# A change to a kernel

A Trainium2 kernel in raw Bass. Each change is traced through the code before it is run; then its result is given, and at the end why.

## The kernel

This version passes the check below. Parts that the changes do not touch are left out, as marked.

~~~python
from contextlib import ExitStack
import concourse.bass as bass
from concourse import mybir
F32 = mybir.dt.float32
F32R = mybir.dt.float32r
BF16 = mybir.dt.bfloat16
F8 = mybir.dt.float8e4
I8 = mybir.dt.int8
I32 = mybir.dt.int32
ALU = mybir.AluOpType
ACT = mybir.ActivationFunctionType
AX = mybir.AxisListType
P = 128
def gat_ffn(nc, x, adj_t, w_seq, a1, a2, w_out, b_out, proj, c1, win1, wout1_t, c2, win2, wout2_t, out):
    N, D = x.shape
    DH = a1.shape[0]
    H = D // DH
    T = N // P
    KD = D // P
    E, R = c1.shape
    KR = R // P
    O = win2.shape[0] - 1
    KO = O // P
    C = 4
    CT = N // C
# ... lines 26 to 46 left out
    s1_dram = nc.dram_tensor("s1_rows", [H, N], F32, kind="Internal").ap()
    with ExitStack() as ctx:
        def sem(name):
            return ctx.enter_context(nc.semaphore(name))
# ... lines 51 to 53 left out
        at = [SBUF_FIRST]
# ... lines 55 to 81 left out
        s1_bc = [place(f"s1_bc{i}", [P, N]) for i in range(2)]
# ... lines 83 to 92 left out
        SIGNS_AT = SETUP_AT
# ... lines 94 to 98 left out
        s1_t = place("s1_t", [H, N], F32, SIGNS_AT + 4 * KD * D)
        adj_stage = place("adj_stage", [P, 2, N], F32, MASKS_AT)
        wa_prod = place("wa_prod", [P, 2, KD, D], F32, S1_AT)
        at[0] = VALS_AT
# ... lines 103 to 106 left out
        at[0] = WEIGHTED_AT
        w_seq_hi = place("w_seq_hi", [P, KD, D], F32R)
        w_seq_lo = place("w_seq_lo", [P, KD, D], F32R)
        at[0] = SMALL_AT
# ... lines 111 to 119 left out
        HALF = KR * CT
        xn2_lo = place("xn2_lo", [P, KD, CT], F32R, ROWS_AT)
        z1_pre = place("z1_pre", [P, C, KR, CT], F32, ROWS_AT + 2 * 4 * HALF)
# ... lines 123 to 126 left out
        at[0] = SEQ_AT
# ... lines 128 to 135 left out
        ones = place("ones", [1, P], F32R)
        wout2_hi = place("wout2_hi", [P, KR, D], F32R, W_OUT_AT)
        wout2_lo = place("wout2_lo", [P, KR, D], F32R, W_OUT_AT + 4 * KR * D)
        proj_sb = place("proj_sb", [P, KD, E])
        proj_hl = place("proj_hl", [P, KD, 2, E], F32R)
        k_int = place("k_int", [P, E], I32)
        k_row = place("k_row", [P, E])
        inv_k = place("inv_k", [P, E])
# ... lines 144 to 146 left out
        col_all.update(rstd=col_all["std"], max=col_all["mean"], support=col_all["sum"], tau=col_all["var"])
        bias1 = place("bias1", [P, KR])
        bias2 = place("bias2", [P, KR])
        c_raw = place("c_raw", [3 * E, 2, R])
        assert at[0] <= EDGES_AT
        at[0] = EDGES_AT
# ... lines 153 to 159 left out
        a_all = place("a_all", [P, T, 3 * E], F32R)
        u_sb = place("u_sb", [P, T, E])
        keep = place("keep", [P, T - T // C, E])
        c_hl = place("c_hl", [3 * E, 2, R], F32R)
# ... lines 164 to 172 left out
        xn2_hi = place("xn2_hi", [P, KD, CT], F32R)
        ENT_TILES = (range(0, T // C), range(T // C, T))
        ENT_AT_BYTE = (ROWS_AT + 5 * 4 * HALF, WORK_AT + 4 * KR * CT)
        ent, col = [], []
        for part, tiles in enumerate(ENT_TILES):
            e = {}
            for i, n in enumerate(("z", "sq", "rest", "sorted", "cum", "mean", "msq", "root", "tau", "pick")):
                e[n] = place(f"ent{part}_{n}", [P, len(tiles), E], F32, ENT_AT_BYTE[part] + 4 * E * len(tiles) * i)
# ... lines 181 to 184 left out
        a_col = place("a_col", [P, T // C, 3 * E], F32, W_OUT_AT + 8 * KD * D + 4 * CT)
        gate2 = place("gate2", [P, KR, CT], F32, STAGE_AT)
        out_rows = place("out_rows", [P, 2, D], F32, STAGE_AT + 4 * KR * CT)
        at[0] = WORK_AT
        z_tmp = place("z_tmp", [P, KR, CT])
        z2_hi = place("z2_hi", [P, KR, CT], F32R)
        z2_lo = place("z2_lo", [P, KR, CT], F32R)
        h_full = [place(f"h_full{i}", [P, CT]) for i in range(2)]
        hr_hi = [place(f"hr_hi{i}", [P, CT], F32R) for i in range(HR)]
        hr_lo = [place(f"hr_lo{i}", [P, CT], F32R) for i in range(HR)]
        a_t = place("a_t", [3 * E, CT], F32R, W_OUT_AT + 8 * KD * D)
# ... lines 196 to 204 left out
        W_OUT_PIECES = len(pieces)
        pieces.append((win1[0:D, :].rearrange("(k p) n -> p k n", p=P), flat_kn(win1_hi[:]), flat_kn(win1_lo[:])))
        WIN1_PIECES = len(pieces)
        for half in range(O // PIECE):
            for k in range(KR):
                o = slice(half * PIECE, (half + 1) * PIECE)
                pieces.append((wout1_v[:, k, o], wout1_hi[:, k, o], wout1_lo[:, k, o]))
        WOUT1_PIECES = len(pieces)
        for k in range(0, KO, PIECE // R):
            o = slice(k, k + PIECE // R)
# ... lines 215 to 225 left out
        s1_saved = sem("s1_saved")
        s1_in = [sem(f"s1_in{i}") for i in range(2)]
# ... lines 228 to 237 left out
        wa_ready = sem("wa_ready")
# ... lines 239 to 244 left out
        s1_turned = sem("s1_turned")
        s1_t_ready = sem("s1_t_ready")
        proj_done = sem("proj_done")
        seq_ready = sem("seq_ready")
        s12_ready = sem("s12_ready")
        edges_ready = sem("edges_ready")
        smax_ready = sem("smax_ready")
        guard_ready = sem("guard_ready")
        shifted_ready = sem("shifted_ready")
        weights_ready = sem("weights_ready")
        signs_act = sem("signs_act")
        signs_dve = sem("signs_dve")
        neg_cut = sem("neg_cut")
        pos_dve = sem("pos_dve")
        pos_pool = sem("pos_pool")
        bank_passed = sem("bank_passed")
        weighted_ready = sem("weighted_ready")
        vals_ready = sem("vals_ready")
        pe_passed_waits = sem("pe_passed_waits")
        sp_passed_waits = sem("sp_passed_waits")
        bank_free = sem("bank_free")
        scale_ready = sem("scale_ready")
        scaled_ready = sem("scaled_ready")
        head_done = sem("head_done")
        piece_in = [sem(f"piece_in{i}") for i in range(2)]
# ... lines 270 to 275 stand in the diff
        h_hi_ready = sem("h_hi_ready")
        h_lo_ready = sem("h_lo_ready")
        y_done = sem("y_done")
        y_low_ready = sem("y_low_ready")
        y_exp_ready = sem("y_exp_ready")
        x_plus_ready = sem("x_plus_ready")
        x2_ready = sem("x2_ready")
        stats2_ready = sem("stats2_ready")
        mean_var2_ready = sem("mean_var2_ready")
        var2_ready = sem("var2_ready")
        std2_ready = sem("std2_ready")
        rstd2_ready = sem("rstd2_ready")
        xn2_ready = sem("xn2_ready")
        xn2_turned = sem("xn2_turned")
        xn2_hi_ready = sem("xn2_hi_ready")
        xn2_lo_ready = sem("xn2_lo_ready")
        u_done = sem("u_done")
        u_ready = sem("u_ready")
        z1_pre_done = sem("z1_pre_done")
        z1_pre_ready = sem("z1_pre_ready")
        k_ready = sem("k_ready")
        ent_step = sem("ent_step")
        var_ready = sem("var_ready")
        var_std_ready = sem("var_std_ready")
        delta_ready = sem("delta_ready")
# ... lines 301 to 319 left out
        o_done = sem("o_done")
        o_ready = sem("o_ready")
        x_view = x.rearrange("(t p) d -> p t d", p=P)
        adj_view = adj_t.rearrange("(t p) n -> t p n", p=P)
        out_view = out.rearrange("(t p) d -> t p d", p=P)
        TQ = T // 4
        block = ctx.enter_context(nc.Block())
        @block.sync
        def _(sp):
            for i in range(2):
                sp.sem_inc(out_saved[i], 16)
            def load_x(q):
                sp.dma_start(x_rows[:, q * TQ:(q + 1) * TQ, :], x_view[:, q * TQ:(q + 1) * TQ, :]).then_inc(x_in[q], 16)
            load_x(0)
            sp.dma_start(w_seq_sb[:], w_seq.rearrange("(k p) n -> p k n", p=P)).then_inc(w_seq_in, 16)
            sp.dma_start(a12[:, 0, :], a1.partition_broadcast(P)).then_inc(a_in, 16)
            sp.dma_start(a12[:, 1, :], a2.partition_broadcast(P)).then_inc(a_in, 16)
            load_x(1)
            load_x(2)
            for i in range(2):
                sp.dma_start(adj_stage[:, i, :], adj_view[i]).then_inc(adj_in[i], 16)
            load_x(3)
            with sp.Fori(1, T // 2) as tp:
                for i in range(2):
                    sp.wait_ge(edges_ready, 2 * tp + i - 1)
                    sp.sem_inc(sp_passed_waits)
                    sp.dma_start(adj_stage[:, i, :], adj_view[bass.ds(2 * tp + i, 1)].rearrange("a p n -> (a p) n"))\
                        .then_inc(adj_in[i], 16)
            for q in range(C):
                sp.wait_ge(s1_t_ready, q + 1)
                sp.dma_start(s1_dram[:, q * CT:(q + 1) * CT], s1_t[:, q * CT:(q + 1) * CT]).then_inc(s1_saved, 16)
            sp.wait_ge(s1_saved, 16 * C)
            sp.wait_ge(wa_ready, 2)
            def load_s1(h, i):
                sp.dma_start(s1_bc[i][:], s1_dram[bass.ds(h, 1), :].rearrange("a n -> (a n)").partition_broadcast(P))\
                    .then_inc(s1_in[i], 16)
            load_s1(0, 0)
            load_s1(1, 1)
            with sp.Fori(1, H // 2) as hp:
                for i in range(2):
                    sp.wait_ge(neg_cut, SIGNS + T * (2 * hp + i - 1))
                    sp.sem_inc(sp_passed_waits)
                    load_s1(2 * hp + i, i)
            def load_piece(n):
                if n >= 2:
                    sp.wait_ge(w_lo_ready, n - 1)
                src, slot = pieces[n][0], stage_of(n)
                if len(src.shape) == 3:
                    slot = slot.rearrange("p (k n) -> p k n", k=src.shape[1])
                sp.dma_start(slot, src).then_inc(piece_in[n % 2], 16)
            sp.wait_ge(vals_ready, H)
            for n in range(W_OUT_PIECES):
                load_piece(n)
            sp.dma_start(proj_sb[:], proj.rearrange("(k p) n -> p k n", p=P)).then_inc(small_in, 16)
            for k in range(KR):
                sp.dma_start(bias1[:, k:k + 1], win1[D:D + 1, k * P:(k + 1) * P].rearrange("a p -> p a")).then_inc(small_in, 16)
                sp.dma_start(bias2[:, k:k + 1], win2[O:O + 1, k * P:(k + 1) * P].rearrange("a p -> p a")).then_inc(small_in, 16)
            sp.wait_ge(neg_cut, SIGNS + T * H)
            sp.wait_ge(pos_dve, N_PDVE * H)
            sp.wait_ge(pos_pool, N_POOL * H)
            for q in range(2):
                sp.dma_start(x2[:, q * TQ:(q + 1) * TQ, :], x_view[:, q * TQ:(q + 1) * TQ, :]).then_inc(x2_in[q], 16)
            sp.wait_ge(head_done, ONE + H)
            def load_hidden(tp):
                for i in range(2):
                    if tp > 0:
                        sp.wait_ge(h_turned, 2 * tp + i - 1)
                    sp.dma_start(hq[i][:], hidden[:, 2 * tp + i, :]).then_inc(hq_in[i], 16)
            load_hidden(0)
            for s in range(3):
                sp.dma_start(c_raw[s * E:(s + 1) * E, 0, :], c1).then_inc(small_in, 16)
                sp.dma_start(c_raw[s * E:(s + 1) * E, 1, :], c2).then_inc(small_in, 16)
            load_piece(W_OUT_PIECES)
            load_piece(W_OUT_PIECES + 1)
            n = W_OUT_PIECES + 2
            for tp in range(1, T // 2):
# ... lines 396 to 400 left out
                elif tp // 2 + 1 < 4:
                    q = tp // 2 + 1
                    sp.dma_start(x2[:, q * TQ:(q + 1) * TQ, :], x_view[:, q * TQ:(q + 1) * TQ, :]).then_inc(x2_in[q], 16)
            for n in range(n, len(pieces)):
                load_piece(n)
            with sp.Fori(0, T // 2) as tp:
                for i in range(2):
                    sp.wait_ge(o_ready, ONE + 2 * tp + i + 1)
                    sp.sem_inc(sp_passed_waits)
                    sp.dma_start(out_view[bass.ds(2 * tp + i, 1)].rearrange("a p n -> (a p) n"), out_rows[:, i, :])\
                        .then_inc(out_saved[i], 16)
            for i in range(2):
                sp.wait_ge(out_saved[i], 16 + 16 * T // 2)
        TPC = T // C
        SMALL_LOADS = 16 * (1 + 2 * KR + 6)
# ... lines 416 to 427 left out
        def _(pool):
# ... lines 429 to 438 left out
            def cut_pos(h, j):
# ... lines 440 to 445 left out
                nc.gpsimd.tensor_tensor(m[:, 1, :].bitcast(I32), edges[:, j, :].bitcast(I32), m[:, 0, :].bitcast(I32),
                                        ALU.subtract).then_inc(pos_pool, 1)
# ... lines 448 to 462 left out
            def lo_piece(n):
                pool.wait_ge(w_hi_ready, n + 1)
                nc.gpsimd.tensor_tensor(pieces[n][2], stage_of(n), pieces[n][1].bitcast(F32), ALU.subtract)\
                    .then_inc(w_lo_ready, 1)
            def head(h, is_last):
                if not is_last:
                    weigh(h + 1)
                for j in range(AHEAD, T):
                    cut_pos(h, j)
                if is_last:
                    for n in range(W_OUT_PIECES):
                        lo_piece(n)
                else:
                    for j in range(AHEAD):
                        cut_pos(h + 1, j)
                    combine(h)
            pool.wait_ge(weights_ready, 4)
            pool.wait_ge(seq_ready, 2 + T)
            weigh(0)
            for j in range(AHEAD):
                cut_pos(0, j)
            with pool.Fori(0, H - 1) as h:
                head(h, False)
            head(H - 1, True)
            nc.gpsimd.iota(k_int[:], pattern=[[1, E]], base=1, channel_multiplier=0).then_inc(k_ready, 1)
            def copy_a(c):
                pool.wait_ge(a_ready, min(c, 1) + 1)
# ... lines 490 to 496 stand in the diff
            for n in range(WOUT1_PIECES + 3, len(pieces)):
                lo_piece(n)
            for c in range(1, C):
                copy_a(c)
        @block.scalar
        def _(act):
            act.sem_inc(seq_ready, 2)
            act.sem_inc(gate2_ready, ONE)
            act.sem_inc(h_full_ready, ONE)
            def deviation(q):
                act.wait_ge(moments_ready, (TPC + 1) * (q + 1))
                ts = slice(q * TPC, (q + 1) * TPC)
                nc.scalar.activation(std[:, ts], mean_var[:, ts, 1], ACT.Sqrt).then_inc(std_ready, 1)
            def copy_xn_hi(t, i):
                act.wait_ge(xn_turned, t + 1)
                act.wait_ge(proj_done, t + 1)
                nc.scalar.activation(flat_kn(xn_hi[i][:]), psum[i][:, :], ACT.Copy).then_inc(xn_hi_ready, 1)
            def adj_tile(tp, i):
                act.wait_ge(adj_in[i], 16 * tp + 16)
                nc.scalar.activation(edges[:, bass.ds(2 * tp + i, 1), :].rearrange("p a n -> p (a n)"), adj_stage[:, i, :],
                                     ACT.Copy, scale=EDGE).then_inc(edges_ready, 1)
            def evict_seq(t, i):
                act.wait_ge(proj_done, 2 + t + 1)
                nc.scalar.activation(seq[:, bass.ds(t, 1), :].rearrange("p a d -> p (a d)"), psum[2 + i][:, :], ACT.Copy)\
                    .then_inc(seq_ready, 1)
            deviation(0)
            copy_xn_hi(0, 0)
            act.wait_ge(w_seq_in, 16)
            nc.scalar.activation(flat_kn(w_seq_hi[:]), flat_kn(w_seq_sb[:]), ACT.Copy).then_inc(w_seq_hi_ready, 1)
            deviation(1)
            for q in range(C):
                if 0 < q < C - 1:
                    deviation(q + 1)
                with act.Fori(q * TPC // 2, (q + 1) * TPC // 2 - (q == C - 1)) as tp:
                    for i in range(2):
                        copy_xn_hi(2 * tp + i + 1, 1 - i)
                        evict_seq(2 * tp + i, i)
                        adj_tile(tp, i)
            copy_xn_hi(T - 1, 1)
            for i in range(2):
                evict_seq(T - 2 + i, i)
                adj_tile(T // 2 - 1, i)
            def sign(h, i, j):
                if j in SIGN_ON_DVE:
                    return
                act.wait_ge(neg_cut, T * h + j + 1)
                nc.scalar.activation(signs[:, j % SIGNS, :], s1_bc[i][:], ACT.Sign,
                                     bias=s12[:, j, bass.ds(H + h, 1)]).then_inc(signs_act, 1)
            def wait_s1(hp, i):
                act.wait_ge(s1_in[i], 16 * hp + 16)
            act.wait_ge(shifted_ready, 3)
            nc.scalar.activation(weight[:, :, :, 0], shifted[:, 0], ACT.Exp, scale=0.2).then_inc(weights_ready, 1)
            nc.scalar.activation(weight[:, :, :, 1], shifted[:, 0], ACT.Exp).then_inc(weights_ready, 1)
            nc.scalar.activation(row_scale[:, :, :, 0], shifted[:, 1], ACT.Exp, scale=-0.8).then_inc(weights_ready, 1)
            nc.scalar.activation(row_scale[:, :, :, 1], shifted[:, 2], ACT.Exp, scale=0.8).then_inc(weights_ready, 1)
            act.wait_ge(s12_ready, 2 + T)
            act.wait_ge(s1_saved, 16 * C)
            wait_s1(0, 0)
            for j in range(AHEAD):
                sign(0, 0, j)
            with act.Fori(0, H // 2 - 1) as hp:
                for i in range(2):
                    for j in range(AHEAD, T):
                        sign(2 * hp + i, i, j)
                    wait_s1(hp + i, 1 - i)
                    for j in range(AHEAD):
                        sign(2 * hp + i + 1, 1 - i, j)
            for j in range(AHEAD, T):
                sign(H - 2, 0, j)
            wait_s1(H // 2 - 1, 1)
            def hi_piece(n):
                act.wait_ge(piece_in[n % 2], 16 * (n // 2 + 1))
                nc.scalar.activation(pieces[n][1], stage_of(n), ACT.Copy).then_inc(w_hi_ready, 1)
            for j in range(T):
                sign(H - 1, 1, j)
                if j >= T - W_OUT_PIECES:
                    hi_piece(j - (T - W_OUT_PIECES))
            def copy_h_hi(t, i):
# ... lines 575 to 599 left out
                        copy_xn2_hi(T - 2 + i - TPC, i, P * (TPC - 2 + i))
            def deviation(q):
                act.wait_ge(var2_ready, q + 1)
                ts = slice(q * TPC, (q + 1) * TPC)
                nc.scalar.activation(std2[:, ts], mean_var2[:, ts, 1], ACT.Sqrt).then_inc(std2_ready, 1)
            def norm_quarter(q):
                for t in range(TPC):
                    copy_xn2_hi(q * TPC + t, t % 2, t * P)
                    if t == 1:
                        copy_a_t(0)
            def z1_pre_quarter(q):
                for k in range(KR):
                    act.wait_ge(z1_pre_done, KR * q + k + 1)
                    nc.scalar.activation(z1_pre[:, q, k, :], psum[6][:, :], ACT.Copy).then_inc(z1_pre_ready, 1)
            def ent_root(part, which):
                if which == 0:
                    act.wait_ge(var_ready, part + 1)
                    nc.scalar.activation(col[part]["std"], col[part]["var"], ACT.Sqrt).then_inc(var_std_ready, 1)
                else:
                    act.wait_ge(delta_ready, part + 1)
                    nc.scalar.activation(ent[part]["root"][:], ent[part]["msq"][:], ACT.Sqrt).then_inc(root_ready, 1)
            def copy_a_t(c):
                act.wait_ge(a_turned, c + 1)
                nc.scalar.activation(a_t[:], psum[0][0:3 * E, :], ACT.Copy).then_inc(a_t_ready, 1)
            act.sem_inc(y_low_ready, 2)
# ... lines 625 to 636 stand in the diff
                    n += 1
            z1_pre_quarter(C - 2)
            hi_piece(n)
            n += 1
            norm_quarter(C - 1)
            z1_pre_quarter(C - 1)
            while n < len(pieces):
                hi_piece(n)
                n += 1
            def chunk(c, first, is_last):
                for o in range(KO):
                    n = KO * c + o
                    act.wait_ge(h_done, n + 1)
                    act.wait_ge(h_split, n + 1)
                    nc.scalar.activation(h_full[o % 2][:], psum[1 + o % 3][:, :], ACT.Gelu).then_inc(h_full_ready, 1)
                    if o in GATE2_AT:
                        k = GATE2_AT[o]
                        act.wait_ge(gate2_done, KR * c + k + 1)
                        if k == 0:
                            act.wait_ge(z2_tmp_ready, ONE + KR * c)
                            if first:
                                act.wait_ge(w_lo_ready, len(pieces))
                        nc.scalar.activation(gate2[:, k, :], psum[0][:, :], ACT.Copy).then_inc(gate2_ready, 1)
                    if o == TURN_A_AT and not is_last:
                        copy_a_t(c + 1)
# ... lines 662 to 668 left out
        def _(dve):
# ... lines 670 to 679 left out
            def moments(q):
                ts = slice(q * TPC, (q + 1) * TPC)
# ... lines 682 to 688 left out
            def norm(t, i):
                nc.vector.tensor_scalar(xn[i][:], x_rows[:, bass.ds(t, 1), :].rearrange("p a s -> p (a s)"),
                                        mean_var[:, bass.ds(t, 1), 0:1].rearrange("p a s -> p (a s)"),
                                        rstd[:, bass.ds(t, 1)], ALU.subtract, ALU.mult).then_inc(xn_ready, 1)
            def cut_xn_lo(t, i):
                dve.wait_ge(xn_hi_ready, t + 1)
                nc.vector.tensor_tensor(flat_kn(xn_lo[i][:]), psum[i][:, :], flat_kn(xn_hi[i][:]).bitcast(F32), ALU.subtract)\
# ... lines 696 to 701 left out
            def evict_s1(q):
                dve.wait_ge(s1_turned, q + 1)
                nc.vector.tensor_copy(s1_t[:, q * CT:(q + 1) * CT], psum[6 + q % 2][0:H, :]).then_inc(s1_t_ready, 1)
# ... lines 705 to 715 left out
            nc.vector.tensor_tensor(flat_kn(w_seq_lo[:]), flat_kn(w_seq_sb[:]), flat_kn(w_seq_hi[:]).bitcast(F32), ALU.subtract)\
                .then_inc(w_seq_lo_ready, 1)
            for s in range(2):
                if s == 1:
                    dve.wait_ge(wa_prod_ready, 1)
                nc.vector.tensor_reduce(wa[:, :, s * H:(s + 1) * H], wa_prod[:, s].rearrange("p k (h d) -> p k h d", d=DH),
                                        AX.X, ALU.add).then_inc(wa_ready, 1)
            dve.wait_ge(wa_ready, 2)
            nc.vector.tensor_copy(wa_hl[:, :, 0, :], wa[:]).then_inc(wa_hi_ready, 1)
            dve.wait_ge(wa_hi_ready, 1)
            nc.vector.tensor_tensor(wa_hl[:, :, 1, :], wa[:], wa_hl[:, :, 0, :].bitcast(F32), ALU.subtract).then_inc(wa_hl_ready, 1)
# ... lines 727 to 754 left out
            nc.vector.tensor_tensor(shifted[:, 0], s2_all, guard_bc, ALU.subtract).then_inc(shifted_ready, 1)
# ... lines 756 to 758 left out
            SETUP_STEPS = steps[0]
            SPLIT_AT = 11
            SPLIT, SCALE = 3, 3
            def split_values(h, i, base):
                v = vals[i][:].rearrange("p t s a d -> p (t s) a d")
                w = weighted[:].rearrange("p t s d -> p (t s) d")
                r = residue[:].rearrange("p t s d -> p (t s) d")
                dve.wait_ge(weighted_ready, 2 * (h + 1))
                nc.vector.tensor_copy(v[:, :, 0, :], w).then_inc(dve_step, 1)
                dve.wait_ge(dve_step, base + 1)
                nc.vector.tensor_tensor(r, w, v[:, :, 0, :], ALU.subtract).then_inc(dve_step, 1)
                dve.wait_ge(dve_step, base + 2)
                nc.vector.tensor_copy(v[:, :, 1, :], r).then_inc(dve_step, 1)
                dve.wait_ge(dve_step, base + 3)
                nc.vector.tensor_tensor(v[:, :, 2, :], r, v[:, :, 1, :], ALU.subtract).then_inc(vals_ready, 1)
            def cut(h, i, j):
# ... lines 775 to 777 left out
                if j in SIGN_ON_DVE:
                    dve.wait_ge(neg_cut, T * h + j + 1)
                    nc.vector.tensor_scalar(g, s1_bc[i][:], neg_s2[:, j, bass.ds(h, 1)], EDGE, ALU.is_lt, ALU.mult)\
                        .then_inc(signs_dve, 1)
                    dve.wait_ge(signs_dve, N_DVE * h + up_to(SIGN_ON_DVE, j))
                else:
                    dve.wait_ge(signs_act, N_ACT * h + up_to(act_tiles, j))
                nc.vector.tensor_tensor(m[:, 0, :].bitcast(I32), edges[:, j, :].bitcast(I32), g.bitcast(I32),
                                        ALU.bitwise_and).then_inc(neg_cut, 1)
                if j not in POS_ON_POOL:
                    dve.wait_ge(neg_cut, SIGNS + T * h + j + 1)
                    nc.vector.tensor_tensor(m[:, 1, :].bitcast(I32), edges[:, j, :].bitcast(I32), m[:, 0, :].bitcast(I32),
                                            ALU.bitwise_xor).then_inc(pos_dve, 1)
            def empty_banks(h, base):
                dve.wait_ge(head_done, ONE + h)
                for b in range(BANKS):
                    dve.wait_ge(bank_passed, BANKS * (GROUPS_FREE + NG * h + NG - 1) + b + 1)
                    nc.vector.tensor_reduce(
                        sums[:, b * Q_PER_BANK:(b + 1) * Q_PER_BANK].rearrange("p q s d -> p (q s) d"),
                        psum[b][:, 0:2 * Q_PER_BANK * SIDE].rearrange("p (g a d) -> p g d a", a=PART, d=DV),
                        AX.X, ALU.add).then_inc(bank_free, 1)
                dve.wait_ge(bank_free, BANKS * (h + 2))
                rs = row_scale[:, :, bass.ds(h, 1), :].rearrange("p t a s -> p t (a s)")
                nc.vector.tensor_tensor(den2[:], sums[:, :, :, DH], rs, ALU.mult).then_inc(dve_step, 1)
                dve.wait_ge(dve_step, base + 1)
                nc.vector.tensor_reduce(den[:], den2[:], AX.X, ALU.add).then_inc(dve_step, 1)
                dve.wait_ge(dve_step, base + 2)
                nc.vector.reciprocal(rden[:], den[:]).then_inc(dve_step, 1)
                dve.wait_ge(dve_step, base + 3)
                nc.vector.tensor_tensor(scale_n[:], rs, rden[:].unsqueeze(2).to_broadcast([P, T, 2]), ALU.mult)\
                    .then_inc(scale_ready, 1)
            def wait_s1(hp, i):
                dve.wait_ge(s1_in[i], 16 * hp + 16)
            dve.sem_inc(neg_cut, SIGNS)
            dve.sem_inc(bank_free, BANKS)
            dve.wait_ge(weights_ready, 4)
            dve.wait_ge(seq_ready, 2 + T)
            wait_s1(0, 0)
            split_values(0, 0, SETUP_STEPS)
            dve.wait_ge(edges_ready, T)
            for j in range(AHEAD):
                cut(0, 0, j)
            def head(h, hp_next, i, is_last):
                for j in range(AHEAD, T):
                    cut(h, i, j)
                    if j == SPLIT_AT and not is_last:
                        split_next(h, i)
                if not is_last:
                    wait_s1(hp_next, 1 - i)
                    for j in range(AHEAD):
                        cut(h + 1, 1 - i, j)
                empty_banks(h, SETUP_STEPS + SPLIT + (SPLIT + SCALE) * h + (0 if is_last else SPLIT))
            def split_next(h, i):
                dve.wait_ge(bank_passed, BANKS * (NG * h + GROUPS_FREE))
                split_values(h + 1, 1 - i, SETUP_STEPS + SPLIT + (SPLIT + SCALE) * h)
            with dve.Fori(0, H // 2 - 1) as hp:
                for i in range(2):
                    head(2 * hp + i, hp + i, i, False)
            head(H - 2, H // 2 - 1, 0, False)
            head(H - 1, 0, 1, True)
            dve.wait_ge(scale_ready, H)
            nc.vector.tensor_tensor(scaled[:], sums[:, :, :, 0:DH], scale_n[:].unsqueeze(3).to_broadcast([P, T, 2, DH]),
                                    ALU.mult).then_inc(scaled_ready, 1)
            dve.wait_ge(scaled_ready, H)
# ... lines 842 to 857 stand in the diff
                    .then_inc(h_lo_ready, 1)
            def add_x(t, i):
                row = x2[:, bass.ds(t, 1), :].rearrange("p a s -> p (a s)")
                dve.wait_ge(y_low_ready, 2 + t + 1)
                dve.wait_ge(x2_ready, t + 1)
                nc.vector.scalar_tensor_tensor(out=x_plus[:, i, :], in0=psum[2 + i][:, :], scalar=0.0, in1=row,
                                               op0=ALU.max, op1=ALU.add).then_inc(x_plus_ready, 1)
                dve.wait_ge(y_exp_ready, t + 1)
                dve.wait_ge(x_plus_ready, 2 + t + 1)
                nc.vector.scalar_tensor_tensor(out=row, in0=y_exp[:, i, :], scalar=-1.0, in1=x_plus[:, i, :],
                                               op0=ALU.add, op1=ALU.add).then_inc(x2_ready, 1)
                dve.wait_ge(x2_ready, 2 + t + 1)
                nc.vector.bn_stats(stats2[:, bass.ds(t, 1), :].rearrange("p a s -> p (a s)"), row).then_inc(stats2_ready, 1)
            def norm(n, i):
                dve.wait_ge(xn2_turned, n + 1)
                nc.vector.tensor_scalar(xn2[i][:], x2[:, bass.ds(n, 1), :].rearrange("p a s -> p (a s)"),
                                        mean_var2[:, bass.ds(n, 1), 0:1].rearrange("p a s -> p (a s)"),
                                        rstd2[:, bass.ds(n, 1)], ALU.subtract, ALU.mult).then_inc(xn2_ready, 1)
            def cut_xn2_lo(n, i, column):
                dve.wait_ge(xn2_hi_ready, n + 1)
                nc.vector.tensor_tensor(
                    xn2_lo[:, :, bass.ds(column, P)], psum[4 + i][:, :].rearrange("p (k n) -> p k n", k=KD),
                    xn2_hi[:, :, bass.ds(column, P)].bitcast(F32), ALU.subtract)\
                    .then_inc(xn2_lo_ready, 1)
            def project_quarter(q):
# ... lines 883 to 898 left out
            def moments(q):
# ... lines 900 to 903 left out
                ts = slice(q * TPC, (q + 1) * TPC)
# ... lines 905 to 913 left out
            def over_e(a):
                return a.unsqueeze(2).to_broadcast([P, a.shape[1], E])
            def over_t(a, part):
                return a.unsqueeze(1).to_broadcast([P, len(ENT_TILES[part]), E])
# ... lines 918 to 920 left out
            def ent_constants():
                dve.wait_ge(k_ready, 1)
                step(nc.vector.tensor_copy(k_row[:], k_int[:]))
                step(nc.vector.memset(keep[:], 1.0))
                step(nc.vector.reciprocal(inv_k[:], k_row[:]))
                step(nc.vector.memset(keep[:, :, 0:1], 0.0))
            def ent_norm(part):
# ... lines 928 to 931 left out
                step(nc.vector.tensor_scalar(col["mean"], col["sum"], 1.0 / E, None, ALU.mult))
                step(nc.vector.tensor_tensor(e["z"], u, over_e(col["mean"]), ALU.subtract))
                step(nc.vector.tensor_tensor(e["sq"], e["z"], e["z"], ALU.mult))
                step(nc.vector.tensor_reduce(col["sum"], e["sq"], AX.X, ALU.add))
                nc.vector.tensor_scalar(col["var"], col["sum"], 1.0 / E, EPS, ALU.mult, ALU.add).then_inc(var_ready, 1)
            def ent_sort(part):
# ... lines 938 to 943 left out
                step(nc.vector.tensor_tensor(e["z"], e["z"], over_e(col["max"]), ALU.subtract))
# ... lines 945 to 953 left out
            def ent_delta(part):
# ... lines 955 to 962 left out
                step(nc.vector.tensor_tensor(e["msq"], e["msq"], e["cum"], ALU.subtract))
                step(nc.vector.tensor_tensor(e["msq"], over_t(inv_k[:], part), e["msq"], ALU.subtract))
                nc.vector.tensor_scalar(e["msq"], e["msq"], 0.0, None, ALU.max).then_inc(delta_ready, 1)
            def ent_values(part):
                e, _, col = views(part)
                dve.wait_ge(root_ready, part + 1)
                step(nc.vector.tensor_tensor(e["tau"], e["mean"], e["root"], ALU.subtract))
                step(nc.vector.tensor_tensor(e["sq"], e["tau"], e["sorted"], ALU.is_le))
                step(nc.vector.tensor_reduce(col["support"], e["sq"], AX.X, ALU.add))
                step(nc.vector.tensor_tensor(e["pick"], over_t(k_row[:], part), over_e(col["support"]), ALU.is_equal))
                step(nc.vector.tensor_tensor(e["pick"], e["pick"], e["tau"], ALU.mult))
                step(nc.vector.tensor_reduce(col["tau"], e["pick"], AX.X, ALU.add))
                step(nc.vector.tensor_tensor(e["z"], e["z"], over_e(col["tau"]), ALU.subtract))
                step(nc.vector.tensor_scalar(e["z"], e["z"], 0.0, None, ALU.max))
                step(nc.vector.tensor_tensor(e["a"], e["z"], e["z"], ALU.mult))
                a = a_all[:, ENT_TILES[part][0]:ENT_TILES[part][-1] + 1, :]
                step(nc.vector.tensor_copy(a[:, :, 0:E], e["a"]))
                step(nc.vector.tensor_copy(a[:, :, 2 * E:3 * E], e["a"]))
                nc.vector.tensor_tensor(a[:, :, E:2 * E], e["a"], a[:, :, 0:E].bitcast(F32), ALU.subtract).then_inc(a_ready, 1)
            dve.sem_inc(x_plus_ready, 2)
            dve.sem_inc(x2_ready, 2)
            cut_h_lo(0, 0)
            def evict_u(q):
                dve.wait_ge(u_done, 2 * (q + 1))
                u = psum[7][:, 0:2 * TPC * E].rearrange("p (t s e) -> p t e s", s=2, e=E)
                nc.vector.tensor_reduce(u_sb[:, q * TPC:(q + 1) * TPC, :], u, AX.X, ALU.add)\
                    .then_inc(u_ready, 1)
# ... lines 990 to 1002 stand in the diff
            last = (C - 1) * TPC
            norm(last, 0)
            norm(last + 1, 1)
            evict_u(C - 2)
            for t in range(TPC):
                cut_xn2_lo(last + t, t % 2, t * P)
                if t + 2 < TPC:
                    norm(last + t + 2, t % 2)
            def start_z1(c, k):
                dve.wait_ge(gate1_done, KR * c + k + 1)
                nc.vector.scalar_tensor_tensor(out=z_tmp[:, k, :], in0=z1_pre[:, bass.ds(c, 1), k, :].rearrange("p a n -> p (a n)"),
                                               scalar=bias1[:, k:k + 1], in1=psum[0][:, :],
                                               op0=ALU.add, op1=ALU.mult).then_inc(z1_tmp_ready, 1)
            def split_z1(c):
                hi, lo = z1_parts(c)
                dve.wait_ge(z1_tmp_ready, KR * (c + 1))
                nc.vector.tensor_copy(hi, z_tmp[:].rearrange("p k n -> p (k n)")).then_inc(z1_hi_ready, 1)
                dve.wait_ge(z1_hi_ready, c + 1)
                nc.vector.tensor_tensor(lo, z_tmp[:].rearrange("p k n -> p (k n)"), hi.bitcast(F32), ALU.subtract).then_inc(z1_ready, 1)
            def start_z2(c):
                dve.wait_ge(gate2_ready, ONE + KR * (c + 1))
                dve.wait_ge(h_used, HR + KO * (c + 1))
                for k in range(KR):
                    nc.vector.scalar_tensor_tensor(out=z_tmp[:, k, :], in0=psum[4 + k][:, :], scalar=bias2[:, k:k + 1],
                                                   in1=gate2[:, k, :], op0=ALU.add, op1=ALU.mult).then_inc(z2_tmp_ready, 1)
            def split_z2(c):
# ... lines 1029 to 1032 left out
                nc.vector.tensor_tensor(z2_lo[:], z_tmp[:], z2_hi[:].bitcast(F32), ALU.subtract).then_inc(z2_ready, 1)
# ... lines 1034 to 1039 left out
            def split_h(c, o):
# ... lines 1041 to 1045 left out
                nc.vector.tensor_tensor(hr_lo[o % HR][:], h_full[o % 2][:], hr_hi[o % HR][:].bitcast(F32), ALU.subtract)\
# ... lines 1047 to 1073 left out
            evict_u(C - 1)
# ... lines 1075 to 1086 left out
        def _(pe):
# ... lines 1088 to 1157 left out
            with pe.Fori(0, H // 2) as hp:
                for i in range(2):
                    for g in range(NG):
                        group(2 * hp + i, i, g)
# ... lines 1162 to 1167 left out
            def out_project(t, i):
# ... lines 1169 to 1174 left out
                mm(psum[2 + i][:, :], ones[:], b_hi[:], start=False, stop=False)
                mm(psum[2 + i][:, :], ones[:], b_lo[:], start=False, stop=True).then_inc(y_done, 1)
# ... lines 1177 to 1204 left out
                m.then_inc(z1_pre_done, 1)
            def scores(q, tiles):
                for t in tiles:
                    pe.wait_ge(xn2_lo_ready, 2 + q * TPC + t + 1)
                    column = slice(t * P, (t + 1) * P)
                    for k in range(KD):
                        for part, left in enumerate((xn2_hi, xn2_lo)):
                            m = mm(psum[7][:, 2 * t * E:2 * (t + 1) * E], left[:, k, column],
                                   proj_hl[:, k].rearrange("p s e -> p (s e)"), start=(k == 0 and part == 0),
                                   stop=(k == KD - 1 and part == 1))
                m.then_inc(u_done, 1)
            def turn_a(c):
                pe.wait_ge(a_col_ready, c + 1)
                pe.sem_inc(pe_passed_waits)
                for t in range(TPC):
                    m = nc.tensor.transpose(psum[0][0:3 * E, t * P:(t + 1) * P], a_col[:, t, :], ident[:])
                m.then_inc(a_turned, 1)
            def gate(which, r, done):
                mm(psum[0][:, :], c_hl[:, which, r * P:(r + 1) * P], a_t[:], start=True, stop=True).then_inc(done, 1)
            def gate1(c, r):
                if r == 0:
                    pe.wait_ge(a_t_ready, c + 1)
                else:
                    pe.wait_ge(z1_tmp_ready, KR * c + r)
                gate(0, r, gate1_done)
# ... lines 1230 to 1236 stand in the diff
                if q == C - 1:
                    gate1(0, 0)
                pe.wait_ge(xn2_lo_ready, 2 + (q + 1) * TPC)
                z1_pre_part(q, 0)
                if q == C - 1:
                    gate1(0, 1)
                scores(q, [TPC - 1])
                z1_pre_part(q, 1)
            pe.sem_inc(h_lo_ready, 2)
            pe.sem_inc(y_done, 2)
            pe.sem_inc(xn2_turned, 2)
            pe.sem_inc(xn2_lo_ready, 2)
# ... lines 1249 to 1255 stand in the diff
                    first_factor(q - 1)
            for t in range(TPC):
                turn_xn2((C - 1) * TPC + t, t % 2)
                if t == 1:
                    turn_a(0)
            first_factor(C - 1)
            def final(c, t):
                pe.wait_ge(z2_ready, c + 1)
                pe.wait_ge(o_ready, ONE + TPC * c + max(t - 1, 0))
                left, right = (z2_hi, z2_lo), (wout2_hi, wout2_lo)
                for k in range(KR):
                    for l, s in HI_LO:
                        m = mm(psum[6 + t % 2][:, :], left[l][:, k, t * P:(t + 1) * P], right[s][:, k, :],
                               start=(k == 0 and l == s), stop=(k == KR - 1 and s == 1))
                m.then_inc(o_done, 1)
            def chunk(c, first, is_last):
                z1 = [part.rearrange("p (k n) -> p k n", k=KR) for part in z1_parts(c)]
                def up(o):
                    if o == 0:
                        pe.wait_ge(z1_ready, c + 1)
                    pe.wait_ge(h_full_ready, ONE + KO * c + max(o - 2, 0))
                    if first and o % (PIECE // P) == 0:
                        pe.wait_ge(w_lo_ready, WIN1_PIECES + KR * (o // (PIECE // P) + 1))
                    pe.sem_inc(pe_passed_waits)
                    left = (wout1_hi, wout1_lo)
# ... lines 1281 to 1285 left out
                def down(o):
# ... lines 1287 to 1289 left out
                    if first and o % (PIECE // R) == 0:
                        pe.wait_ge(w_lo_ready, WOUT1_PIECES + o // (PIECE // R) + 1)
# ... lines 1292 to 1347 left out
~~~

## The check

Each version is built for the chip and then run in the instruction-level simulator with its race detector on. The run must end, and the outputs must be finite and agree with the reference within bounds. A version can fail by a data race, a semaphore race, a deadlock, NaN or inf, wrong values, a read of memory that it has not written, or a refusal by the build. The simulator fills memory that was never written with NaN and refuses most reads of bytes that still belong to an earlier tile.

## Change 1, to the kernel above

~~~diff
--- before.py
+++ after.py
@@ -270,6 +270,7 @@
         w_hi_ready = sem("w_hi_ready")
         w_lo_ready = sem("w_lo_ready")
         small_in = sem("small_in")
+        ones_ready = sem("ones_ready")
         small_ready = sem("small_ready")
         hq_in = [sem(f"hq_in{i}") for i in range(2)]
         h_turned = sem("h_turned")
@@ -490,7 +491,18 @@
                 if c > 0:
                     pool.wait_ge(a_turned, c)
                 nc.gpsimd.tensor_copy(a_col[:], a_all[:, c * TPC:(c + 1) * TPC, :].bitcast(F32)).then_inc(a_col_ready, 1)
-            for n in range(W_OUT_PIECES, WOUT1_PIECES + 3):
+            def small_parts():
+                pool.wait_ge(small_in, SMALL_LOADS)
+                nc.gpsimd.tensor_copy(proj_hl[:, :, 0, :], proj_sb[:]).then_inc(small_ready, 1)
+                nc.gpsimd.tensor_copy(c_hl[:], c_raw[:]).then_inc(small_ready, 1)
+                pool.wait_ge(small_ready, 2)
+                nc.gpsimd.tensor_tensor(proj_hl[:, :, 1, :], proj_sb[:], proj_hl[:, :, 0, :].bitcast(F32), ALU.subtract)\
+                    .then_inc(small_ready, 1)
+                nc.gpsimd.tensor_tensor(c_hl[2 * E:3 * E], c_raw[2 * E:3 * E], c_hl[2 * E:3 * E].bitcast(F32), ALU.subtract)\
+                    .then_inc(small_ready, 1)
+            lo_piece(W_OUT_PIECES)
+            small_parts()
+            for n in range(W_OUT_PIECES + 1, WOUT1_PIECES + 3):
                 lo_piece(n)
             pool.wait_ge(y_done, 2 + T)
             copy_a(0)
@@ -625,12 +637,13 @@
             copy_h_hi(0, 0)
             n = W_OUT_PIECES
             for q in range(C):
-                if q > 1:
-                    z1_pre_quarter(q - 2)
+                if q == 2:
+                    z1_pre_quarter(0)
                 project_quarter(q)
                 deviation(q)
                 if q == 2:
                     ent_root(0, 0)
+                    z1_pre_quarter(1)
                     ent_root(0, 1)
                 for _ in range(2):
                     hi_piece(n)
@@ -842,16 +855,7 @@
             nc.vector.tensor_tensor(hidden[:, :, DH * (H - 1):DH * H], scaled[:, :, 0, :], scaled[:, :, 1, :], ALU.add)\
                 .then_inc(head_done, 1)
             dve.wait_ge(head_done, ONE + H)
-            nc.vector.memset(ones[:].bitcast(F32), 1.0).then_inc(small_ready, 1)
-            def small_parts():
-                dve.wait_ge(small_in, SMALL_LOADS)
-                nc.vector.tensor_copy(proj_hl[:, :, 0, :], proj_sb[:]).then_inc(small_ready, 1)
-                nc.vector.tensor_copy(c_hl[:], c_raw[:]).then_inc(small_ready, 1)
-                dve.wait_ge(small_ready, 3)
-                nc.vector.tensor_tensor(proj_hl[:, :, 1, :], proj_sb[:], proj_hl[:, :, 0, :].bitcast(F32), ALU.subtract)\
-                    .then_inc(small_ready, 1)
-                nc.vector.tensor_tensor(c_hl[2 * E:3 * E], c_raw[2 * E:3 * E], c_hl[2 * E:3 * E].bitcast(F32), ALU.subtract)\
-                    .then_inc(small_ready, 1)
+            nc.vector.memset(ones[:].bitcast(F32), 1.0).then_inc(ones_ready, 1)
             def cut_h_lo(t, i):
                 dve.wait_ge(h_hi_ready, t + 1)
                 nc.vector.tensor_tensor(flat_kn(h_lo[i][:]), psum[i][:, :], flat_kn(h_hi[i][:]).bitcast(F32), ALU.subtract)\
@@ -990,13 +994,13 @@
             for q in range(C):
                 project_quarter(q)
                 moments(q)
+                if q == 0:
+                    ent_constants()
                 if q == 1:
-                    small_parts()
-                    ent_constants()
-                if 0 < q < C - 1:
-                    evict_u(q - 1)
+                    evict_u(0)
                 if q == 2:
                     ent_norm(0)
+                    evict_u(1)
                     ent_sort(0)
                     ent_delta(0)
                     ent_values(0)
@@ -1230,7 +1234,7 @@
             def first_factor(q):
                 pe.wait_ge(w_lo_ready, WIN1_PIECES)
                 if q == 0:
-                    pe.wait_ge(small_ready, 5)
+                    pe.wait_ge(small_ready, 4)
                 else:
                     pe.wait_ge(u_ready, q)
                 scores(q, range(TPC - 1))
@@ -1249,7 +1253,7 @@
             pe.wait_ge(bank_free, BANKS * (H + 1))
             turn_h(0, 0, 16)
             pe.wait_ge(w_lo_ready, W_OUT_PIECES)
-            pe.wait_ge(small_ready, 1)
+            pe.wait_ge(ones_ready, 1)
             for q in range(C):
                 project_quarter(q)
                 if q > 0:
~~~

### Trace

1. The hunks, in order.
- H1: new semaphore `ones_ready`.
- H2: GpSimd gains `small_parts()`. It writes `proj_hl` and `c_hl`, reads `proj_sb` and `c_raw`, waits on `small_in` and on `small_ready` 2, and runs after `lo_piece(W_OUT_PIECES)`.
- H3: ScalarE `z1_pre_quarter(1)` moves from the head of q=3 to between `ent_root(0, 0)` and `ent_root(0, 1)` in q=2 (`psum[6]`, `z1_pre`, `z1_pre_done`).
- H4: the VectorE memset of `ones` increments `ones_ready`. VectorE's `small_parts` is removed, with its `small_in` and `small_ready` waits.
- H5: VectorE `ent_constants()` moves to q=0. `evict_u(0)` stays at q=1. `evict_u(1)` moves behind `ent_norm(0)` (`psum[7]`, `u_sb`, `u_done`, `u_ready`).
- H6: TensorE waits for `small_ready` 4 instead of 5.
- H7: TensorE waits for `ones_ready` 1 instead of `small_ready` 1.

2. Semaphore counts. `small_ready` now gets four increments, all from GpSimd: copy 1, copy 2, subtract 3, subtract 4. The wait at 2 sits before both subtracts, so only the two copies can meet it. TensorE's 4 needs all four. `ones_ready` has one increment and one wait. The counts agree.

3. Removed waits. VectorE loses `small_in`, and it reads `bias1` and `bias2`, which load under that semaphore. `start_z1` waits for `gate1_done` and `start_z2` for `gate2_ready`. Both follow TensorE's wait on `small_ready` 4, which follows `pool.wait_ge(small_in, SMALL_LOADS)`. The chain holds.

4. Can GpSimd's early `small_in` wait deadlock? SMALL_LOADS counts 1 + 2·KR + 6 DMAs. The six `c_raw` loads are issued after `head_done` ONE+H and `load_hidden(0)`, and before `load_piece(W_OUT_PIECES)`. The `lo_piece(W_OUT_PIECES)` in front of `small_parts` needs that later piece, so all small loads are already issued when GpSimd waits. No cycle forms here.

5. Are the bytes of `proj_hl` and `c_hl` free this early? `proj_hl` is placed between `proj_sb` and `k_int`, and `c_raw` later in the same run. `proj_sb` is loaded after `vals_ready` H, and `k_int` is written by GpSimd earlier still. `c_hl` lies in the `EDGES_AT` run. SyncE passes `neg_cut` SIGNS+T·H, `pos_dve` and `pos_pool` before it issues the `c_raw` loads that complete `small_in`, so every read of `edges` precedes the write. What overlays these bytes is in left-out lines.

6. `ent_constants()` at q=0. It waits for `k_ready`, which the iota raises right after `head(H - 1, True)` on GpSimd. `keep` is also in the `EDGES_AT` run. The `pos_pool` edge reads precede the TensorE groups, and so `bank_passed`, which `empty_banks` waited on. This move is ordered.

7. TensorE order. The loop runs `project_quarter(q)`, then `first_factor(q - 1)` for q>0. `first_factor(1)` therefore comes after `project_quarter(2)`. It waits for `u_ready` 1 (raised at VectorE q=1) and for `xn2_lo_ready` up to 2 + 2·TPC, and it raises `u_done` to 3 and 4 and `z1_pre_done` to 3 and 4. Two `z1_pre_part` calls per quarter give KR=2.

8. ScalarE at q=2, new order: `z1_pre_quarter(0)`, `project_quarter(2)`, `deviation(2)`, `ent_root(0, 0)`, `z1_pre_quarter(1)`, `ent_root(0, 1)`, two `hi_piece`. `z1_pre_quarter(1)` needs `z1_pre_done` 3 and 4 from `first_factor(1)`. In the old order VectorE's `evict_u(1)` needed `u_done` 4 before `ent_norm(0)`, so `first_factor(1)` up to its last `scores` needs nothing from ScalarE at or after `ent_root(0, 0)`. That includes `w_lo_ready` WIN1_PIECES, already needed by `first_factor(0)`. `z1_pre_part(1, 1)` must wait for the copy of k=0 out of `psum[6]`, which is the first half of the moved call. The body of `z1_pre_part` is left out.

9. Why the two moves pair up. If the last `scores(1, ...)` sits behind `z1_pre_part(1, 0)`, and that part only needs quarter 0's copies, nothing blocks. VectorE: `ent_norm(0)` raises `var_ready` 1 using `u_sb` tiles 0..TPC-1 from `evict_u(0)`. Its wait on `u_ready` is in left-out lines, and an entire `project_quarter(2)` lies between. Then `evict_u(1)` waits for `u_done` 4, which is reachable by step 8. `ent_sort` needs `var_std_ready` 1, raised before ScalarE blocks on `z1_pre_done`. `ent_delta` raises `delta_ready`, and ScalarE reaches `ent_root(0, 1)` once TensorE finishes `z1_pre_part(1, 1)`. Nobody waits in a circle.

10. PSUM banks under the new order. `evict_u(1)` reads bank 7 after `u_done` 4. TensorE rewrites bank 7 in `first_factor(2)` only after `u_ready` 2. TensorE's `z1_pre_part(1, 1)` writes bank 6, not 7. ScalarE's bank-6 reads each follow a `z1_pre_done` count. `z1_pre[:, 1]` is written earlier than before: it lies at ROWS_AT + 8·HALF bytes plus slot 1, that is 12·HALF to 16·HALF. `xn2_lo` covers 4·KD·CT bytes from ROWS_AT, which is 8·HALF if KD=4, and `ent0` starts at 20·HALF. The slot meets neither, and the write still follows `z1_pre_done` 3.

11. Legality on GpSimd. All operands are in SBUF, so the ban on PSUM is not touched. A GpSimd `tensor_tensor` subtract into an F32R tile with an F32-bitcast input has the same form as `lo_piece`. New forms are `tensor_copy` from F32 into F32R, and the slice `c_hl[2 * E:3 * E]`, which starts at partition 2E. Both inputs and the output start at that same partition. E is not printed. With 3·E ≤ 128 and VectorE accepting the slice, a start at a multiple of 32 is likely. The Trainium skill does not say whether GpSimd may copy into float32r, or which start partitions it accepts.

12. Values. The lo part is formed as source minus the stored hi part, so hi plus lo reproduces the source whatever rounding the copy applies. For `c_hl`, rows 0..2E-1 hold hi and rows 2E..3E-1 become lo, as on VectorE. The Trainium skill, GPSIMD Engine Reference, warns that consecutive Pool instructions are no barrier between cores. `pool.wait_ge(small_ready, 2)` stands between the copies and the subtracts that read them. The two subtracts touch different tiles, and the neighbouring `lo_piece` calls touch the weight pieces.

13. Delay to `w_lo_ready`. `lo_piece(W_OUT_PIECES + 1)` now follows `small_parts`, which waits only on DMAs already issued. `load_piece` on SyncE is delayed but not blocked.

14. Weighing. No printed line shows a race, a miscount or a cycle. The residual risks are a refusal of the GpSimd F32R copy or partition slice, and waits in left-out lines. The riskiest new access is GpSimd's early write of `c_hl` in the `EDGES_AT` run. It is closed by `pool.wait_ge(small_in, SMALL_LOADS)` behind SyncE's `head_done` wait. The version is expected to pass.

Verdict before the run: it passes the check (chance of passing: 66 in 100).

### Result

The version failed with a data race.

~~~text
RaceCondition: Serialization hazard (Pool instruction with Q7 core 2 reading SBUF partitions 32-47 then Pool instruction with Q7 core 0 reading SBUF partitions 32-47): the earlier instruction is Pool instruction #225 and engine Pool is only synchronized with Pool instructions through #224 when the current instruction issues; two Q7 cores both reading, or both writing, the same 16 SBUF partitions at the same time can corrupt data and hang the Pool engine (seen on trn2 hardware). Make the Pool engine wait for the earlier instruction's completion before it issues the current one.
Earlier instruction:
I-540 :  PL TensorTensor wait:S[small_ready]>=2 out=[dt.float32r@proj_hl_113_set+16:[[128, 128], [32, 4], [1, 16]]] in=[dt.float32@proj_sb_112_set:[[64, 128], [1, 64]], dt.float32@proj_hl_113_set:[[128, 128], [32, 4], [1, 16]]] op=AluOpType.subtract  update:S[small_ready]++1
Current instruction:
I-541 :  PL TensorTensor out=[dt.float32r@c_hl_136_set+16384:[[512, 16], [1, 512]]] in=[dt.float32@c_raw_125_set+16384:[[512, 16], [1, 512]], dt.float32@c_hl_136_set+16384:[[512, 16], [1, 512]]] op=AluOpType.subtract  update:S[small_ready]++1
~~~

## Trying a fix

Instruction #225 is the `proj_hl` subtract on partitions 0-127, so Q7 core 2 reads 32-47. The current instruction is the `c_hl` subtract: offset 16384 over a row of 512 elements is partition 32, with 16 partitions, hence E = 16. Cores count from the operand's start, so core 0 reads 32-47. `pool.wait_ge(small_ready, 2)` covers only the copies, through #224. Moving both subtracts to GpSimd set this off; step 12 weighed only the tiles, which differ.

The same slip follows at once: `lo_piece(W_OUT_PIECES + 1)` brings core 2 back to 32-47 behind the `c_hl` subtract, waiting only on `w_hi_ready`. The repair tried here waits for the third `small_ready` increment before that subtract and for the fourth after it. At the end of `small_parts()`, the second wait covers whatever Pool instruction comes next.

~~~diff
--- before.py
+++ after.py
@@ -499,6 +499,8 @@
                 nc.gpsimd.tensor_tensor(proj_hl[:, :, 1, :], proj_sb[:], proj_hl[:, :, 0, :].bitcast(F32), ALU.subtract)\
                     .then_inc(small_ready, 1)
+                pool.wait_ge(small_ready, 3)
                 nc.gpsimd.tensor_tensor(c_hl[2 * E:3 * E], c_raw[2 * E:3 * E], c_hl[2 * E:3 * E].bitcast(F32), ALU.subtract)\
                     .then_inc(small_ready, 1)
+                pool.wait_ge(small_ready, 4)
             lo_piece(W_OUT_PIECES)
             small_parts()
~~~

The only source of increment 3 is the `proj_hl` subtract, and of increment 4 the `c_hl` subtract, so each wait holds Pool until the shifted core assignment can no longer overlap. Both producers precede their waits on the same queue, so no cycle arises, and TensorE's count of 4 stands. No bytes are added. The remaining risk is a later fault that this one hid, in the moved VectorE or ScalarE calls or in left-out waits; that risk looks modest. Chance of passing: 86 in 100.

The patched version passed the check.

The pass confirms that a full wait between the subtracts cures the reported hazard. The chip was not part of the run. No run tested `pool.wait_ge(small_ready, 4)` alone, so its need before `lo_piece(W_OUT_PIECES + 1)` rests on the code. The patch gives up overlap between neighbouring Pool instructions at those two points and keeps the whole change; no other printed place needs mending.

## Why change 1 failed

The deciding rule comes from the message: two Q7 cores must not both read, or both write, the same 16 partitions at the same time, whatever the tiles. Before the change both subtracts ran on VectorE, which has no Q7 cores, so this hazard could not arise between them or against a `lo_piece`. The message says that it can corrupt data and hang the Pool engine, as seen on trn2 hardware. This kernel was not run on a chip.

The trace in hindsight. Step 12 went wrong: "The two subtracts touch different tiles, and the neighbouring `lo_piece` calls touch the weight pieces." That sentence is true, but it does not settle the hazard: the step cited the warning about Q7 cores and then assumed that only shared bytes matter.

Step 11 saw that `c_hl[2 * E:3 * E]` starts at partition 2E but asked only whether the build would accept it. The code shows the pattern without the value of E: an instruction with a nonzero start partition sits between two full-width ones, with no wait on GpSimd's own count on either side. `lo_piece` waits only on `w_hi_ready`, which ScalarE raises.

Step 14 therefore ranked the wrong access as riskiest, and its "No printed line shows a race" was false, since both subtracts are printed. Step 5 also misplaced `k_int`: the iota stands behind the W_OUT_PIECES `lo_piece` calls, whose loads SyncE issues after `vals_ready` H, so it is not "earlier still". Step 13 says that `small_parts` waits only on DMAs already issued, but it also waits for its own two copies through `small_ready` 2. The fault rests on neither. The counts in step 2 hold, and the patched version keeps them: four increments of `small_ready`, and TensorE's wait at 4.

To carry over. When GpSimd compute instructions start at different partitions, count the Q7 cores from each operand's start and compare the partitions that each core reads and writes. Where two different cores would both read, or both write, the same 16 partitions, look for something that makes GpSimd wait for the earlier instruction's completion before it issues the later one, even if the tiles differ. Two instructions whose operands start at the same partition give the same core the same partitions and do not meet this hazard.
